# A change to a kernel

A Trainium2 kernel in raw Bass. Each change is traced through the code before it is run; then its result is given, and at the end why.

## The inputs

From the reference program:

~~~python
kernel_name = 'mk_adaln_d1_jaxref_r2_5b31fd'
~~~

The reference program's inputs, by name, type and shape:

~~~text
L0_attn_x: float32 [4, 2048, 512]
L0_attn_Wq: float32 [512, 512]
L0_attn_bq: float32 [512]
L0_attn_Wk: float32 [512, 512]
L0_attn_bk: float32 [512]
L0_attn_Wv: float32 [512, 512]
L0_attn_bv: float32 [512]
L0_attn_Wo: float32 [512, 512]
L0_attn_bo: float32 [512]
L0_ffn_w_gate: float32 [1408, 512]
L0_ffn_w_up: float32 [1408, 512]
L0_ffn_w_down: float32 [512, 1408]
L0_c: float32 [4, 512]
L0_wmod: float32 [512, 3072]
~~~

## The kernel

This version passes the check below. Parts that the changes do not touch are left out, as marked.

~~~python
from contextlib import ExitStack
import concourse.bass as bass
from concourse import mybir
ALU = mybir.AluOpType
ACT = mybir.ActivationFunctionType
AX = mybir.AxisListType
F32 = mybir.dt.float32
F16 = mybir.dt.float16
I32 = mybir.dt.int32
U32 = mybir.dt.uint32
P = 128
B, L, D = 4, 2048, 512
H, HD = 16, 32
BH = B * H
TOP = L // 5
NQ = TOP + TOP % 2
QT = -(-NQ // P)
# ... lines 18 to 20 left out
KC = D // P
FC = FF // P
TB = 4
N = TB * P
TILES = L // P
NT = B * TILES
KROWS = 3 * HD
# ... lines 28 to 41 left out
def need(eng, sem, value):
    if isinstance(value, int) and value <= 0:
        return
    eng.wait_ge(sem, value)
# ... lines 46 to 52 left out
class Memory:
    def __init__(self, nc, stack):
        self.nc, self.stack, self.used = nc, stack, []
    def sb(self, name, shape, dtype):
        return self.stack.enter_context(self.nc.sbuf_tensor(name, shape, dtype))
    def ps(self, name, shape):
        return self.stack.enter_context(self.nc.psum_tensor(name, shape, F32))
    def sem(self, name):
        self.used.append(self.nc.alloc_semaphore(name))
        return self.used[-1]
    def sems(self, name, n):
        return [self.sem(f"{name}{k}") for k in range(n)]
# ... lines 65 to 67 left out
def queries(nc, keep, io, scratch, con, proj, h_hi, h_lo):
    BLOCKS = B * L // N
    PER_B = L // N
    PROJ_IN = {2: 1, 6: 2, 9: 3}
    PROJ_AT = {5: 1, 8: 2, 11: 3}
    with ExitStack() as stack:
# ... lines 74 to 80 stand in the diff
        mv = m.sb("mv", [P, TB, 2], F32)
        rstd = m.sb("rstd", [P, TB], F32)
# ... lines 83 to 91 left out
        mm = [m.ps(f"q_mm{k}", [P, D]) for k in range(4)]
        nps = m.ps("nps", [P, N])
        pst = m.ps("p0_modT", [P, D])
# ... lines 95 to 97 left out
        c_silu, mod_ready, mod_done = keep.sem("c_silu"), keep.sem("mod_ready"), keep.sem("mod_done")
        modT_ready, modT_done = keep.sem("modT_ready"), keep.sem("modT_done")
# ... lines 100 to 112 left out
        with nc.Block() as block:
# ... lines 114 to 158 left out
            def _(pool):
                pool.memset(con["ident"][:, :], 0.0).then_inc(ident_done, 1)
                pool.wait_ge(ident_done, 1)
                pool.affine_select(out=con["ident"][:, :], in_=con["ident"][:, :], compare_op=ALU.not_equal, fill=1.0,
                                   base=0, pattern=[[-1, P]], channel_multiplier=1).then_inc(consts_ready, 1)
                pool.memset(half[:, :], -0.5).then_inc(half_set, 1)
                pool.wait_ge(half_set, 1)
                def inverse_deviation(n):
# ... lines 167 to 172 left out
                    pool.tensor_tensor(shift[:, :], mv[:, :, 0], rstd[:, :], ALU.mult).then_inc(var_eps, 1)
                    pool.wait_ge(var_eps, n * 3 + 3)
                    pool.tensor_scalar(shift[:, :], shift[:, :], -1.0, None, ALU.mult).then_inc(rstd_done, 1)
                def low_of_h(n):
                    for k in range(2):
                        half_of = slice(k * KC // 2, (k + 1) * KC // 2)
                        pool.wait_ge(hhi_done, n * 2 + k + 1)
# ... lines 180 to 187 stand in the diff
                    if n + 1 < BLOCKS:
                        low_of_h(n + 1)
            @block.vector
            def _(ve):
                def moments(n):
                    ve.wait_ge(x_loaded[n % 3], n // 3 * 16 + 16)
                    need(ve, mv_done, n)
                    for t in range(TB):
                        last = ve.bn_stats(stats[:, t, :], xt[n % 3][:, t, :])
                    last.then_inc(stats_done, 1)
                    ve.wait_ge(stats_done, n + 1)
                    need(ve, rstd_done, n)
                    for t in range(TB):
                        last = ve.bn_aggr(mv[:, t, :], stats[:, t, :])
                    last.then_inc(mv_done, 1)
                def low_of_weights(k):
                    ve.wait_ge(proj_hi, k + 1)
                    ve.scalar_tensor_tensor(out=proj[k][1][:, :, :], in0=wt[k % 2][:, :, :], scalar=W_UP,
                                            in1=proj[k][0][:, :, :], op0=ALU.mult, op1=ALU.subtract).then_inc(proj_lo, 1)
# ... lines 207 to 213 left out
                def norms(n):
                    ve.wait_ge(sq_done, n + 1)
                    need(ve, nrm_turned, n)
                    ve.tensor_reduce(nrm[:, :], sq[:, :, :].rearrange("p t (h r) -> p (t h) r", r=HD), AX.X,
                                     ALU.add).then_inc(nrm_done, 1)
                ve.wait_ge(consts_ready, 1)
                ve.tensor_copy(con["ident16"][:, :], con["ident"][:, :])
# ... lines 221 to 234 stand in the diff
                        moments(n + 2)
# ... lines 236 to 245 left out
            def _(act):
# ... lines 247 to 249 left out
                def center(n):
                    act.wait_ge(rstd_done, n + 1)
                    for t in range(TB):
                        last = act.activation(xt[n % 3][:, t, :], xt[n % 3][:, t, :], ACT.Identity, bias=shift[:, t:t + 1],
                                              scale=rstd[:, t:t + 1])
                    last.then_inc(xhat_done, 1)
# ... lines 256 to 274 left out
                def take_norms(n):
                    act.wait_ge(nrm_turned, n + 1)
                    need(act, nrm_stored, n * 16)
                    act.activation(nrmT[:, :], nps[0:H, :], ACT.Copy).then_inc(nrmT_done, 1)
                act.wait_ge(c_loaded, 16)
# ... lines 280 to 288 stand in the diff
                    if n >= 1:
# ... lines 290 to 302 left out
            def _(pe):
                def turn(n, chunks):
                    pe.wait_ge(xhat_done, n + 1)
                    for c in chunks:
                        need(pe, h_done, n * KC + c - 1)
                        for t in range(TB):
                            last = pe.transpose(tp[c % 2][:, t * P:(t + 1) * P], xt[n % 3][:, t, c * P:(c + 1) * P],
                                                con["ident"][:, :])
                        last.then_inc(h_turned, 1)
# ... lines 312 to 317 left out
                def query(n, t):
                    if t == 0:
                        pe.wait_ge(hlo_done, n * 2 + 2)
                    need(pe, q_done, n * TB - TB + t + 1)
                    for k in range(KC):
                        hi, lo = (s[n % 2][:, k, t * P:(t + 1) * P] for s in (h_hi, h_lo))
                        pe.matmul(mm[t][:, :], hi, wq_hi[:, k, :], start=k == 0, stop=False)
                        pe.matmul(mm[t][:, :], hi, wq_lo[:, k, :], start=False, stop=False)
                        last = pe.matmul(mm[t][:, :], lo, wq_hi[:, k, :], start=False, stop=k == KC - 1)
                    last.then_inc(q_ready, 1)
# ... lines 328 to 378 stand in the diff
    UNIT_IN = {2 * 8 + k - 1 if k else 1: k for k in range(UNITS)}
    with ExitStack() as stack:
# ... lines 381 to 384 left out
        v32 = m.sb("v32", [P, H, TB, VCOLS], F32)
        zeros = m.sb("zeros", [P, D], F32)
# ... lines 387 to 396 stand in the diff
        f_mg = m.sb("f_magic", [P, FF], F32)
        f_quant = m.sb("f_quant", [P, FF], F32)
        f_hi, f_lo = ([m.sb(f"f_{k}", [P, FC, P], F16),
                       spare[:, FF + at:FF + at + FF // 2].bitcast(F16).rearrange("p (c n) -> p c n", n=P)]
                      for k, at in (("hi", 0), ("lo", FF // 2)))
# ... lines 402 to 427 stand in the diff
        g_ps = [m.ps(f"g_ps{k}", [P, N]) for k in range(2)]
        bias_loaded, ones_set, zeros_set = keep.sem("bias_loaded"), keep.sem("ones_set"), keep.sem("zeros_set")
        h_in = keep.sems("h_in", 2)
# ... lines 431 to 433 left out
        wmod_in, mod2_ready, mod2_step, mod2_done, mod_stored = (
            keep.sems("wmod_in", 2), keep.sem("mod2_ready"), keep.sem("mod2_step"), keep.sem("mod2_done"), keep.sem("mod_stored"))
# ... lines 436 to 442 left out
        rows_set, list_step, marked = keep.sem("l_rows_set"), keep.sem("l_step"), keep.sem("l_marked")
        summed, taken, list_moved, list_in, list_turned = (keep.sem("l_summed"), keep.sem("l_taken"), keep.sem("l_moved"),
                                                           keep.sem("l_in"), keep.sem("l_turned"))
        (wk_hi, wk_lo), (wv_hi, wv_lo) = proj[1:3]
        o_blocks = scratch["o"].rearrange("b (j t p) d -> (b j) p t d", t=TB, p=P)
# ... lines 448 to 469 left out
        def last_unit(s, g):
            return UNIT_IN.get((s * GROUPS + g) // KC - 1)
        with nc.Block() as block:
            @block.sync
            def _(sp):
# ... lines 475 to 502 left out
                def store_keys(s):
                    b, j = divmod(ORDER[s], PER_B)
                    sp.wait_ge(klo_done, s + 1)
                    for part, t in ((0, k_hi), (1, k_lo)):
                        sp.dma_start(scratch["k"][part, b].rearrange("(c p) l -> p c l", p=P)[:, :, j * N:(j + 1) * N],
                                     t[:, :, :]).then_inc(k_stored, 16)
# ... lines 509 to 523 left out
                for k in range(2):
                    at = 2 * (k + 1) * D
                    sp.dma_start(work[k][:, :].rearrange("p (k n) -> p k n", k=KC),
                                 io["wmod"].rearrange("(k p) n -> p k n", p=P)[:, :, at:at + 2 * D]).then_inc(wmod_in[k], 16)
                sp.wait_ge(zeros_set, 1)
# ... lines 529 to 557 stand in the diff
            def _(pool):
                pool.iota(row_i[:, :, :], pattern=[[P, TILES], [0, QH]], base=0, channel_multiplier=1).then_inc(rows_set, 1)
# ... lines 560 to 562 left out
                def scale_unit(i):
                    n = columns(i)
                    pool.wait_ge(f_read, i + 1)
                    pool.tensor_tensor(blocks(f_quant[:, 0:n]), blocks(f_quant[:, 0:n]), per_block(f_scale[:, 0:n // BLK], n // BLK),
                                       ALU.mult).then_inc(f_done, 1)
                for s in range(BLOCKS):
                    if unit_at(s, 0) is not None:
                        scale_unit(unit_at(s, 0))
                    pool.wait_ge(khi_done, s + 1)
# ... lines 572 to 577 stand in the diff
                    n = columns(i)
                    nb = n // BLK
                    src, mg = f_src[i % 2][:, 0:n], f_mg[:, 0:n]
# ... lines 581 to 604 left out
                def low_of_unit(i, k):
                    if k < len(banks_of(i)):
                        c0, n = banks_of(i)[k]
                        ve.wait_ge(fhi_done, banks_before(i) + k + 1)
                        ve.scalar_tensor_tensor(out=f_lo[i % 2][:, c0:c0 + n, :],
                                                in0=bank_of(i, k)[:, 0:n * P].rearrange("p (c n) -> p c n", n=P),
                                                scalar=F_UP, in1=f_hi[i % 2][:, c0:c0 + n, :], op0=ALU.mult,
                                                op1=ALU.subtract).then_inc(flo_done, 1)
                def take_values(s, t):
                    if t == 0:
                        need(ve, v_stored, s * 16)
# ... lines 616 to 640 stand in the diff
                    ve.wait_ge(settled, k + 1)
                    ve.tensor_scalar(trial[:, :], best[:, :], 1 << (BITS - 1 - k), None, ALU.bitwise_or).then_inc(tried, 1)
                    ve.wait_ge(tried, k + 1)
                    ve.tensor_scalar(a[:, :], nrm[:, :], trial[:, :].bitcast(F32), None, ALU.is_ge, ALU.add,
                                     accum_out=count[:, :]).then_inc(counted, 1)
# ... lines 646 to 650 left out
                def rank(g):
# ... lines 652 to 671 left out
                    elif g == 6:
# ... lines 673 to 676 left out
                        ve.tensor_scalar(e[:, :], r[:, :], -1.0, None, ALU.add).then_inc(slot_done, 1)
                def codes():
                    for k in range(2):
                        ve.wait_ge(slot_turned, k + 1)
                        turned = g_ps[k][:, :].rearrange("p (t s h) -> p s t h", s=2, h=BH)
                        ve.tensor_copy(slotT[:, :, :].rearrange("p (s k t) h -> p s k t h", s=2, k=2)[:, :, k, :, :], turned)\
                          .then_inc(list_step, 1)
# ... lines 684 to 690 stand in the diff
                    ve.wait_ge(list_step, 6)
                    ve.tensor_scalar(low_i[:, :, :], low_i[:, :, :], LOW - 1, None, ALU.bitwise_and).then_inc(list_step, 1)
# ... lines 693 to 717 stand in the diff
                ve.memset(zeros[:, :], 0.0).then_inc(zeros_set, 1)
# ... lines 719 to 721 left out
                    ve.tensor_tensor(pair[:, k * BH:(k + 1) * BH], con["ident"][:, 0:BH], con["ident"][:, BH:P], ALU.add)\
                      .then_inc(pairs_set, 1)
                ve.memset(shift[:, 0:BH], 0.0).then_inc(pairs_set, 1)
                ve.tensor_copy(shift[:, BH:P], con["ident"][:, 0:BH]).then_inc(pairs_set, 1)
                ve.wait_ge(pairs_set, 5)
                ve.wait_ge(bias_loaded, 32)
                for s in range(BLOCKS):
                    for g in range(GROUPS):
# ... lines 730 to 732 left out
                            count_trial(k)
# ... lines 734 to 755 stand in the diff
                def high_of_unit(i, k):
                    if k < len(banks_of(i)):
                        c0, n = banks_of(i)[k]
                        act.wait_ge(f_turned, banks_before(i) + k + 1)
                        if k == 0 and i >= 2:
                            act.wait_ge(f_stored[i % 2], 16 * stores_through(i - 2))
# ... lines 762 to 771 stand in the diff
                        at = s * GROUPS + g
# ... lines 773 to 778 left out
                        if g == KC:
# ... lines 780 to 789 stand in the diff
                    for k in range(KC):
# ... lines 791 to 806 left out
                def turn_unit(i, k):
                    if k < len(banks_of(i)):
                        c0, n = banks_of(i)[k]
                        if k == 0:
                            pe.wait_ge(f_done, i + 1)
                            if i == 1:
                                pe.wait_ge(taken, PARTS)
# ... lines 814 to 817 left out
                        for c in range(n):
# ... lines 819 to 832 stand in the diff
                        pe.wait_ge(pairs_set, 5)
                    pe.wait_ge(counted, k + 1)
                    pe.matmul(c_ps[:, 0:1], pair[:, :], count[:, :], start=True, stop=True).then_inc(summed_up, 1)
                def offsets(g):
# ... lines 837 to 843 left out
                    elif g == 7:
                        pe.wait_ge(slot_done, 1)
                        for k in range(2):
                            for t in range(4):
                                at = (k * 4 + t) * P
# ... lines 849 to 867 stand in the diff
                for s in range(BLOCKS):
                    for g in range(GROUPS):
                        at = s * GROUPS + g
                        if g < KC:
# ... lines 872 to 890 stand in the diff
    FULL = 2 * (QT - 1)
    CH = FULL + 1
    HALF = L // 2
# ... lines 894 to 900 left out
# ... lines 901 to 908 stand in the diff
        q_max = [m.sb(f"q_max{u}", [KROWS, NQ], F16) for u in range(2)]
        q_exp = [m.sb(f"q_exp{u}", [KROWS + 2, NQ], F16) for u in range(2)]
# ... lines 911 to 914 left out
        zeros = m.sb("o_zeros", [P, D], F32)
# ... lines 916 to 926 left out
# ... lines 927 to 935 stand in the diff
# ... lines 936 to 938 left out
        o_done, o_turned, o_step, o_divided = (keep.sem("o_done"), keep.sem("o_turned"), keep.sem("o_step"),
# ... lines 940 to 946 stand in the diff
        k_d = [scratch["k"][part].rearrange("b (h r) l -> (b h) r l", r=HD) for part in range(2)]
        def rows_of(t, total=NQ):
            return min(P, total - t * P)
# ... lines 950 to 961 left out
        with nc.Block() as block:
# ... lines 963 to 1001 left out
            def in_turn(i, u, d):
# ... lines 1003 to 1005 left out
# ... lines 1006 to 1031 stand in the diff
                    if h % H == 0:
                        pool.wait_ge(o_zeroed, 16 * (L // N) * (h // H + 1))
                    for t in range(QT):
# ... lines 1035 to 1046 stand in the diff
                    scatter(h)
                for u in range(2):
                    pool.wait_ge(o_stored[u], 16 * QT * BH // 2)
            @block.vector
            def _(ve):
                ve.memset(k_exp[0][KROWS:KROWS + 2, :], 1.0).then_inc(kmax_ones, 1)
# ... lines 1053 to 1057 left out
                ident = con["ident"][:, :].rearrange("p (j r) -> p j r", r=HD)
                ve.tensor_reduce(group[:, :], ident, AX.X, ALU.add).then_inc(groups_set, 1)
                ve.tensor_reduce(same_row[:, :], con["ident"][:, :].rearrange("p (j r) -> p r j", r=HD), AX.X, ALU.add)\
# ... lines 1061 to 1328 left out
        TB = 4
# ... lines 1330 to 1438 left out
                def moments(t, t4):
                    ve.wait_ge(x2_done, t + 1)
                    ve.bn_stats(stats[:, :], x2[t4 % 4][:, :]).then_inc(fst_done, 1)
                    hold(ve, fst_done, t + 1, ve_held)
                    ve.bn_aggr(mv[:, :], stats[:, :]).then_inc(fmv_done, 1)
# ... lines 1444 to 1532 left out
                def modulate(t, b):
                    hold(pool, fmv_done, t + 1, pool_held)
                    pool.tensor_scalar(rstd[:, :], mv[:, 1:2], EPS, None, ALU.add).then_inc(fve_done, 1)
                    pool.wait_ge(fve_done, t + 1)
                    pool.tensor_tensor(rstd[:, :], rstd[:, :], half[:, :], ALU.pow).then_inc(frs_done, 1)
                    hold(pool, fxh_done, t + 1, pool_held)
                    pool.tensor_tensor(h[:, :], h[:, :], vec["cb"][:, b, :], ALU.mult).then_inc(cb_done, 1)
                    hold(pool, cb_done, t + 1, pool_held)
                    pool.tensor_tensor(h[:, :], h[:, :], vec["sb"][:, b, :], ALU.add).then_inc(h2_done, 1)
# ... lines 1542 to 1702 left out
def build(nc, io):
    with ExitStack() as top:
        keep = Memory(nc, top)
        def dram(name, shape, dtype):
            return nc.dram_tensor(name, shape, dtype, kind="Internal").ap()
        scratch = {
# ... lines 1709 to 1711 left out
            "q": dram("q_d", [B, L, D], F32),
            "k": dram("k_d", [2, B, D, L], F16),
# ... lines 1714 to 1720 stand in the diff
            "ident": keep.sb("ident", [P, P], F32),
            "ident16": keep.sb("ident16", [P, P], F16),
            "p_bias": keep.sb("p_bias", [P, 1], F32),
            "modT": keep.sb("modT", [P, 2, KC, B], F32),
            "c_silu": keep.sb("c_silu", [P, KC, B], F32),
            "chosen": keep.sb("chosen", [P, QT, BH], U32),
            "o_zeroed": keep.sem("o_zeroed"),
            "f_in": keep.sem("f_in"),
# ... lines 1729 to 1746 stand in the diff
        "w_up": "L0_ffn_w_up", "w_down": "L0_ffn_w_down", "cT": "L0_c", "wmod": "L0_wmod"}
_TURNED = ("wqT", "wkT", "wvT", "woT", "cT")
def kernel(**inputs):
# ... lines 1750 to 1754 left out
    arrays, io = {}, {}
# ... lines 1756 to 1763 left out
        io[name] = nc.dram_tensor(f"in_{name}", a.shape, _mybir.dt.from_np(a.dtype), kind="ExternalInput").ap()
# ... lines 1765 to 1768 left out
~~~

## The check

Each version is built for the chip and then run in the instruction-level simulator with its race detector on. The run must end, and the outputs must be finite and agree with the reference within bounds. A version can fail by a data race, a semaphore race, a deadlock, NaN or inf, wrong values, a read of memory that it has not written, or a refusal by the build. The simulator fills memory that was never written with NaN and refuses most reads of bytes that still belong to an earlier tile.

## Change 1, to the kernel above

~~~diff
--- before.py
+++ after.py
@@ -74,7 +74,7 @@
         m = Memory(nc, stack)
         cT = m.sb("cT", [P, KC, B], F32)
         wmod = m.sb("wmod", [P, KC, 2 * D], F32)
-        mods = m.sb("mods", [B, 2, D], F32)
+        mods = m.sb("mods", [32 + B, D], F32)
         wt = [m.sb(f"wt{u}", [P, KC, D], F32) for u in range(2)]
         xt = [m.sb(f"x{u}", [P, TB, D], F32) for u in range(3)]
         stats = m.sb("stats", [P, TB, 6], F32)
@@ -180,8 +180,8 @@
                         pool.tensor_tensor(h_lo[n % 2][:, half_of, :], h32[:, half_of, :], h_hi[n % 2][:, half_of, :],
                                            ALU.subtract).then_inc(hlo_done, 1)
                 inverse_deviation(0)
+                low_of_h(0)
                 inverse_deviation(1)
-                low_of_h(0)
                 for n in range(BLOCKS):
                     if n + 2 < BLOCKS:
                         inverse_deviation(n + 2)
@@ -221,14 +221,14 @@
                 ve.memset(con["p_bias"][:, :], P_LOG_UP)
                 moments(0)
                 ve.wait_ge(mod_ready, 1)
-                ve.tensor_copy(mods[:, 0, :], mm[0][0:B, :]).then_inc(mod_done, 1)
+                ve.tensor_copy(mods[0:B, :], mm[0][0:B, :]).then_inc(mod_done, 1)
+                ve.tensor_scalar(mods[32:32 + B, :], mm[1][32:32 + B, :], 1.0, None, ALU.add).then_inc(mod_done, 1)
+                ve.wait_ge(modT_ready, 1)
+                for s in range(2):
+                    ve.tensor_copy(con["modT"][:, s, :, :], (pst, nps)[s][:, 0:KC * B].rearrange("p (k b) -> p k b", k=KC))\
+                      .then_inc(modT_done, 1)
+                low_of_weights(0)
                 moments(1)
-                ve.wait_ge(mod_ready, 2)
-                ve.tensor_scalar(mods[:, 1, :], mm[1][0:B, :], 1.0, None, ALU.add).then_inc(mod_done, 1)
-                low_of_weights(0)
-                ve.wait_ge(modT_ready, 1)
-                ve.tensor_copy(con["modT"][:, :, :, :], pst[:, 0:2 * KC * B].rearrange("p (s k b) -> p s k b", s=2, k=KC))\
-                  .then_inc(modT_done, 1)
                 ve.wait_ge(bq_loaded, 16)
                 for n in range(BLOCKS):
                     if n + 2 < BLOCKS:
@@ -280,9 +280,9 @@
                 act.activation(con["c_silu"][:, :, :], cT[:, :, :], ACT.Silu).then_inc(c_silu, 1)
                 center(0)
                 high_of_weights(0)
+                act.wait_ge(modT_done, 2)
+                modulate(0, range(KC))
                 center(1)
-                act.wait_ge(modT_done, 1)
-                modulate(0, range(KC))
                 for n in range(BLOCKS):
                     if n + 1 < BLOCKS:
                         modulate(n + 1, range(0, 2))
@@ -328,51 +328,79 @@
                 pe.wait_ge(c_silu, 1)
                 for k in range(2):
                     pe.wait_ge(wmod_loaded[k], 16)
-                    for c in range(KC):
-                        last = pe.matmul(mm[k][0:B, :], con["c_silu"][:, c, :], wmod[:, c, k * D:(k + 1) * D],
+                for c in range(KC):
+                    for k in range(2):
+                        last = pe.matmul(mm[k][32 * k:32 * k + B, :], con["c_silu"][:, c, :], wmod[:, c, k * D:(k + 1) * D],
                                          start=c == 0, stop=c == KC - 1)
-                    last.then_inc(mod_ready, 1)
+                last.then_inc(mod_ready, 1)
                 pe.wait_ge(consts_ready, 1)
+                turn(0, range(0, 2))
                 pe.wait_ge(mod_done, 2)
                 for s in range(2):
+                    lanes = slice(32 * s, 32 * s + B)
                     for c in range(KC):
-                        at = (s * KC + c) * B
-                        last = pe.transpose(pst[:, at:at + B], mods[:, s, c * P:(c + 1) * P], con["ident"][0:B, 0:B])
+                        last = pe.transpose((pst, nps)[s][:, c * B:(c + 1) * B], mods[lanes, c * P:(c + 1) * P], con["ident"][lanes, lanes])
                 last.then_inc(modT_ready, 1)
-                turn(0, range(KC))
+                turn(0, range(2, KC))
                 pe.wait_ge(proj_lo, 1)
                 for n in range(BLOCKS):
-                    if n + 1 < BLOCKS:
-                        turn(n + 1, range(0, 2))
-                    query(n, 0)
-                    if n + 1 < BLOCKS:
-                        turn(n + 1, range(2, KC))
-                    query(n, 1)
+                    if n == 0:
+                        query(0, 0)
+                        turn(1, range(0, 2))
+                        query(0, 1)
+                        turn(1, range(2, KC))
+                    else:
+                        if n + 1 < BLOCKS:
+                            turn(n + 1, range(0, 2))
+                        query(n, 0)
+                        if n + 1 < BLOCKS:
+                            turn(n + 1, range(2, KC))
+                        query(n, 1)
                     if n >= 2:
                         turn_norms(n - 2)
                     query(n, 2)
                     query(n, 3)
                 for n in (BLOCKS - 2, BLOCKS - 1):
                     turn_norms(n)
-def keys_values(nc, keep, io, scratch, con, proj, h_hi, h_lo):
+def queries_of(t):
+    return min(P, NQ - t * P)
+def fetch_queries(pool, scratch, con, early, h):
+    q_rows = scratch["q"].rearrange("b l (h r) -> (b l h) r", r=HD)
+    u = h % 2
+    need(pool, early["q_cut"], h - 1)
+    for t in range(QT):
+        n = queries_of(t)
+        pool.indirect_dma_start(early["q_sel"][u][0:n, t, :], None, q_rows,
+                                bass.IndirectOffsetOnAxis(ap=con["chosen"][0:n, t, h:h + 1], axis=0))\
+            .then_inc(early["q_in"][u], 16)
+def cut_queries(pool, early, h):
+    u = h % 2
+    sel, split = early["q_sel"][u], early["q_split"][u]
+    pool.wait_ge(early["q_in"][u], (h // 2 + 1) * 16 * QT)
+    need(pool, early["q_turned"], h - 1)
+    pool.tensor_copy(split[:, :, 0:2 * HD].rearrange("p t (k r) -> p t k r", k=2),
+                     sel[:, :, :].unsqueeze(2).to_broadcast([P, QT, 2, HD])).then_inc(early["q_high"], 1)
+    pool.wait_ge(early["q_high"], h + 1)
+    pool.tensor_tensor(split[:, :, 2 * HD:3 * HD], sel[:, :, :], split[:, :, 0:HD], ALU.subtract).then_inc(early["q_cut"], 1)
+def keys_values(nc, keep, io, scratch, con, proj, h_hi, h_lo, early):
     BLOCKS = B * L // N
     PER_B = L // N
     ORDER = [BLOCKS - 2, BLOCKS - 1] + list(range(BLOCKS - 2))
     GROUPS = 2 * KC
     BITS = 31
     W = L // 2
-    LOW = 64
+    LOW = 32
+    LOW_BITS = 5
     HIGH = -(-NQ // LOW)
-    QUARTERS = 4
-    QH = BH // QUARTERS
-    HALF = LOW // 2
-    PARTS = 2 * QUARTERS
+    PARTS = 8
+    QH = BH // PARTS
+    SLOTS = HIGH * LOW
     CHOOSE = GROUPS
-    MODS_AT = {GROUPS + 1: 2, GROUPS + 3: 3, 2 * GROUPS + 1: 4, 2 * GROUPS + 3: 5}
+    MODS = 2 * GROUPS + 1
     RANK = 5 * GROUPS
     MARK = 6 * GROUPS + 1
     SUM = MARK + 2
-    LIST = 8 * GROUPS + 3
+    LIST = SUM + 2 * PARTS + 5
     GATE_UNITS = FF // P
     UNITS = GATE_UNITS + B
     F_STEPS = 7
@@ -387,10 +415,10 @@
         spare = m.sb("t_spare", [P, 3 * W], F32)
         bv = m.sb("bv", [P, D], F32)
         bk = m.sb("bk", [P, KC], F32)
-        mods = m.sb("mods2", [B, 4, D], F32)
-        sgn = m.sb("sgn", [B, D], F32)
-        mag = m.sb("mag", [B, D], F32)
-        raw = m.sb("raw", [B, D], F32)
+        mods = m.sb("mods2", [P, D], F32)
+        sgn = m.sb("sgn", [P, D], F32)
+        mag = m.sb("mag", [P, D], F32)
+        raw = m.sb("raw", [P, D], F32)
         work = [m.sb(f"work{u}", [P, 2 * KC * D], F32) for u in range(2)]
         f_src = [m.sb("f_src", [P, FF], F32), spare[:, 0:FF]]
         f_amax, f_scale, f_inv = (m.sb(f"f_{k}", [P, FF // BLK], F32) for k in ("amax", "scale", "inv"))
@@ -402,26 +430,26 @@
         nrm, a, e = (spare[:, k * W:(k + 1) * W] for k in range(3))
         r = m.sb("t_r", [P, W], F32)
         ones = m.sb("t_ones", [P, W], F32)
-        pair = m.sb("t_pair", [P, P], F32)
+        pair = m.sb("t_pair", [P, P], F16)
         shift = m.sb("t_shift", [P, P], F32)
         best = m.sb("t_best", [P, 1], I32)
         trial = m.sb("t_trial", [P, 1], I32)
-        count = m.sb("t_count", [P, 1], F32)
+        count = m.sb("t_count", [P, 1], F16)
         enough = m.sb("t_enough", [P, 1], I32)
         left = m.sb("t_left", [P, 1], F32)
         slotT = m.sb("l_slotT", [P, TILES, BH], F32)
         high_i = m.sb("l_high_i", [P, TILES, BH], I32)
         low_i = m.sb("l_low_i", [P, TILES, BH], I32)
-        high = m.sb("l_high", [P, QUARTERS, TILES, QH], F16)
-        low = m.sb("l_low", [P, QUARTERS, TILES, QH], F16)
+        high = m.sb("l_high", [P, PARTS, TILES, QH], F16)
+        low = m.sb("l_low", [P, PARTS, TILES, QH], F16)
         row_i = m.sb("l_row_i", [P, TILES, QH], I32)
         row = m.sb("l_row", [P, TILES, QH], F16)
         base_i = m.sb("l_base_i", [P, BH], I32)
         base = m.sb("l_base", [P, BH], F32)
         row_at = [m.sb(f"l_row_at{u}", [P, TILES, HIGH, QH], F16) for u in range(2)]
-        low_at = [w[:, :].bitcast(F16).rearrange("p (c t h) -> p c t h", c=HALF, t=TILES) for w in work]
-        blocks_of = m.sb("l_blocks", [HIGH * QH, QUARTERS, QH, LOW], F16)
-        lists = m.sb("l_lists", [BH, HIGH * LOW], F16)
+        low_at = [w[:, 0:LOW * TILES * QH // 2].bitcast(F16).rearrange("p (c t h) -> p c t h", c=LOW, t=TILES) for w in work]
+        blocks_of = m.sb("l_blocks", [HIGH * QH, PARTS, QH, LOW], F16)
+        lists = m.sb("l_lists", [BH, SLOTS], F16)
         mm = [m.ps(f"mm{k}", [P, D]) for k in range(4)]
         f_ps = m.ps("f_ps", [P, N])
         c_ps = m.ps("c_ps", [P, N])
@@ -529,29 +557,30 @@
                 for s in range(BLOCKS):
                     next_unit(s, 0)
                     done_unit(s, 0)
-                    if s == 7:
+                    if s == 6:
                         load_unit(1)
                     next_unit(s, KC)
-                    if 8 <= s < 8 + PER_B:
-                        sp.dma_start(o_blocks[s - 8], zeros[:, :].unsqueeze(1).to_broadcast([P, TB, D]))\
+                    if 1 <= s < 1 + PER_B:
+                        sp.dma_start(o_blocks[s - 1], zeros[:, :].unsqueeze(1).to_broadcast([P, TB, D]))\
                           .then_inc(con["o_zeroed"], 16)
-                    store_keys(s)
-                    if s == 3:
-                        sp.wait_ge(mod2_done, 4)
-                        sp.dma_start(scratch["mod"][:, 2:6, :], mods[:, :, :]).then_inc(mod_stored, 16)
-                    if s * GROUPS < SUM + PARTS <= (s + 1) * GROUPS:
+                    if s * GROUPS < SUM + 2 * PARTS <= (s + 1) * GROUPS:
                         sp.wait_ge(taken, PARTS)
                         for h in range(QH):
                             sp.dma_start(list_blocks[h], blocks_of[h:HIGH * QH:QH, :, h, :]).then_inc(list_moved, 16)
                         sp.wait_ge(list_moved, 16 * QH)
                         sp.dma_start(lists[:, :], scratch["list"]).then_inc(list_in, 16)
+                    store_keys(s)
+                    if s == 3:
+                        sp.wait_ge(mod2_done, 4)
+                        for n in range(4):
+                            sp.dma_start(scratch["mod"][:, 2 + n, :], mods[32 * n:32 * n + B, :]).then_inc(mod_stored, 16)
                     done_unit(s, KC)
                     if s + 2 < BLOCKS:
                         load_h(s + 2)
                     store_values(s)
                 sp.wait_ge(k_stored, 32 * BLOCKS)
                 sp.wait_ge(v_stored, 16 * BLOCKS)
-                sp.wait_ge(mod_stored, 16)
+                sp.wait_ge(mod_stored, 16 * 4)
                 for u in range(2):
                     sp.wait_ge(f_stored[u], 16 * stores_through(UNITS - 1 - (UNITS - 1 - u) % 2))
             @block.gpsimd
@@ -572,6 +601,15 @@
                     pool.tensor_tensor(k_lo[:, :, :], k32[:, :, :], k_hi[:, :, :], ALU.subtract).then_inc(klo_done, 1)
                     if unit_at(s, KC) is not None:
                         scale_unit(unit_at(s, KC))
+                    if s * GROUPS < LIST + 2 * GROUPS <= (s + 1) * GROUPS:
+                        for u in range(2):
+                            pool.memset(early["q_sel"][u][:, :, :], 0.0).then_inc(early["q_zero"], 1)
+                        pool.wait_ge(early["q_zero"], 2)
+                        pool.wait_ge(early["listed"], 2)
+                        for u in range(2):
+                            fetch_queries(pool, scratch, con, early, u)
+                        for u in range(2):
+                            cut_queries(pool, early, u)
             @block.vector
             def _(ve):
                 def quantise(i, step):
@@ -616,25 +654,26 @@
                     ve.wait_ge(v_ready, s * TB + t + 1)
                     ve.scalar_tensor_tensor(out=v32[:, :, t, 0:HD], in0=heads_of(mm[t][:, :]), scalar=1.0 / W_UP,
                                             in1=heads_of(bv[:, :]), op0=ALU.mult, op1=ALU.add).then_inc(v_done, 1)
-                def take_mod(k):
-                    n = k - 2
-                    ve.wait_ge(mod2_ready, n + 1)
-                    src = g_ps[n % 2][0:B, :]
-                    if k == 3:
-                        ve.tensor_copy(mods[:, n, :], src).then_inc(mod2_done, 1)
-                    elif k == 4:
-                        ve.tensor_scalar(mods[:, n, :], src, 1.0, None, ALU.add).then_inc(mod2_done, 1)
+                def take_mod(n):
+                    if n == 0:
+                        ve.wait_ge(mod2_ready, 1)
+                    lanes = slice(32 * n, 32 * n + B)
+                    src, out = g_ps[0][lanes, :], mods[lanes, :]
+                    if n == 1:
+                        ve.tensor_copy(out, src).then_inc(mod2_done, 1)
+                    elif n == 2:
+                        ve.tensor_scalar(out, src, 1.0, None, ALU.add).then_inc(mod2_done, 1)
                     else:
                         at = 4 * (n // 3)
-                        ve.tensor_scalar(sgn[:, :], src, 0.0, 0.5, ALU.is_ge, ALU.subtract).then_inc(mod2_step, 1)
-                        ve.tensor_copy(raw[:, :], src).then_inc(mod2_step, 1)
+                        ve.tensor_scalar(sgn[lanes, :], src, 0.0, 0.5, ALU.is_ge, ALU.subtract).then_inc(mod2_step, 1)
+                        ve.tensor_copy(raw[lanes, :], src).then_inc(mod2_step, 1)
                         ve.wait_ge(mod2_step, at + 2)
-                        ve.scalar_tensor_tensor(out=mag[:, :], in0=raw[:, :], scalar=-1.0, in1=raw[:, :], op0=ALU.mult,
-                                                op1=ALU.max).then_inc(mod2_step, 1)
+                        ve.scalar_tensor_tensor(out=mag[lanes, :], in0=raw[lanes, :], scalar=-1.0, in1=raw[lanes, :],
+                                                op0=ALU.mult, op1=ALU.max).then_inc(mod2_step, 1)
                         ve.wait_ge(mod2_step, at + 3)
-                        ve.tensor_scalar(mag[:, :], mag[:, :], 0.25, 2.0, ALU.max, ALU.mult).then_inc(mod2_step, 1)
+                        ve.tensor_scalar(mag[lanes, :], mag[lanes, :], 0.25, 2.0, ALU.max, ALU.mult).then_inc(mod2_step, 1)
                         ve.wait_ge(mod2_step, at + 4)
-                        ve.tensor_tensor(mods[:, n, :], sgn[:, :], mag[:, :], ALU.mult).then_inc(mod2_done, 1)
+                        ve.tensor_tensor(out, sgn[lanes, :], mag[lanes, :], ALU.mult).then_inc(mod2_done, 1)
                 def count_trial(k):
                     if k == 0:
                         ve.wait_ge(nrm_loaded, 32)
@@ -684,7 +723,7 @@
                     ve.wait_ge(list_step, 2)
                     ve.tensor_copy(low_i[:, :, :], slotT[:, :, :]).then_inc(list_step, 1)
                     ve.wait_ge(list_step, 3)
-                    ve.tensor_scalar(high_i[:, :, :], low_i[:, :, :], 6, None, ALU.arith_shift_right).then_inc(list_step, 1)
+                    ve.tensor_scalar(high_i[:, :, :], low_i[:, :, :], LOW_BITS, None, ALU.arith_shift_right).then_inc(list_step, 1)
                     ve.wait_ge(rows_set, 1 + B)
                     ve.tensor_copy(row[:, :, :], row_i[:, :, :]).then_inc(list_step, 1)
                     ve.tensor_copy(base[:, :], base_i[:, :]).then_inc(list_step, 1)
@@ -693,25 +732,25 @@
                     ve.wait_ge(list_step, 7)
                     for part, whole in ((high, high_i), (low, low_i)):
                         ve.tensor_copy(part[:, :, :, :].rearrange("p q t h -> p t q h"),
-                                       whole[:, :, :].rearrange("p t (q h) -> p t q h", q=QUARTERS)).then_inc(list_step, 1)
+                                       whole[:, :, :].rearrange("p t (q h) -> p t q h", q=PARTS)).then_inc(list_step, 1)
                     ve.wait_ge(list_step, 9)
-                def mark(p):
-                    q, s = divmod(p, 2)
-                    need(ve, summed, p - 1)
-                    if s == 0:
+                def mark(p, step):
+                    if step == 0:
+                        need(ve, summed, p - 1)
                         for c in range(HIGH):
-                            ve.scalar_tensor_tensor(out=row_at[q % 2][:, :, c, :], in0=high[:, q, :, :], scalar=float(c),
+                            ve.scalar_tensor_tensor(out=row_at[p % 2][:, :, c, :], in0=high[:, p, :, :], scalar=float(c),
                                                     in1=row[:, :, :], op0=ALU.is_equal, op1=ALU.mult)
-                    for c in range(HALF):
-                        made = ve.tensor_scalar(low_at[p % 2][:, c, :, :], low[:, q, :, :], float(s * HALF + c), None, ALU.is_equal)
-                    made.then_inc(marked, 1)
+                    else:
+                        for c in range(LOW):
+                            made = ve.tensor_scalar(low_at[p % 2][:, c, :, :], low[:, p, :, :], float(c), None, ALU.is_equal)
+                        made.then_inc(marked, 1)
                 def rows_of_tokens():
                     ve.wait_ge(list_turned, 1)
                     turned = c_ps[:, 0:QT * BH].rearrange("p (t h) -> p t h", h=BH)
                     ve.scalar_tensor_tensor(out=con["chosen"][:, 0:QT - 1, :], in0=turned[:, 0:QT - 1, :], scalar=float(H),
-                                            in1=base[:, :].unsqueeze(1).to_broadcast([P, QT - 1, BH]), op0=ALU.mult, op1=ALU.add)
+                                            in1=base[:, :].unsqueeze(1).to_broadcast([P, QT - 1, BH]), op0=ALU.mult, op1=ALU.add).then_inc(early["listed"], 1)
                     ve.scalar_tensor_tensor(out=con["chosen"][0:LOW, QT - 1, :], in0=turned[0:LOW, QT - 1, :], scalar=float(H),
-                                            in1=base[0:LOW, :], op0=ALU.mult, op1=ALU.add)
+                                            in1=base[0:LOW, :], op0=ALU.mult, op1=ALU.add).then_inc(early["listed"], 1)
                 ve.memset(v32[:, :, :, HD:VCOLS], 1.0).then_inc(ones_set, 1)
                 ve.wait_ge(ones_set, 1)
                 ve.sem_inc(v_done, TB)
@@ -734,22 +773,24 @@
                         if unit_at(s, g) is not None:
                             for step in (2 * (g % KC), 2 * (g % KC) + 1):
                                 quantise(unit_at(s, g), step)
-                        if g % KC and last_unit(s, g) is not None:
-                            low_of_unit(last_unit(s, g), g % KC - 1)
-                        if at - 1 in MODS_AT:
-                            take_mod(MODS_AT[at - 1])
+                        if g % KC >= 2 and last_unit(s, g) is not None:
+                            low_of_unit(last_unit(s, g), g % KC - 2)
+                        if 0 < at - MODS <= 4:
+                            take_mod(at - MODS - 1)
                         if g > KC:
                             take_values(s, g - KC - 1)
                         if 0 <= at - RANK < GROUPS:
                             rank(at - RANK)
                         if at == MARK - 1:
                             codes()
-                        if 0 <= at - MARK < PARTS:
-                            mark(at - MARK)
+                        if 0 <= at - MARK < 2 * PARTS:
+                            mark(*divmod(at - MARK, 2))
                         if at == LIST + 1:
                             rows_of_tokens()
                         if 0 <= k < BITS:
                             keep_trial(k)
+                        if g % KC == KC - 1 and last_unit(s, g) is not None:
+                            low_of_unit(last_unit(s, g), 2)
                     take_values(s, TB - 1)
             @block.scalar
             def _(act):
@@ -762,10 +803,9 @@
                         act.activation(f_hi[i % 2][:, c0:c0 + n, :], bank_of(i, k)[:, 0:n * P].rearrange("p (c n) -> p c n", n=P),
                                        ACT.Copy, scale=F_UP).then_inc(fhi_done, 1)
                 def take_sums(p):
-                    q, s = divmod(p, 2)
                     act.wait_ge(summed, p + 1)
-                    act.activation(blocks_of[:, q, :, s * HALF:(s + 1) * HALF],
-                                   g_ps[p % 2][0:HIGH * QH, :].rearrange("p (l h) -> p h l", h=QH), ACT.Copy).then_inc(taken, 1)
+                    act.activation(blocks_of[:, p, :, :], g_ps[p % 2][0:HIGH * QH, 0:LOW * QH].rearrange("p (l h) -> p h l", h=QH),
+                                   ACT.Copy).then_inc(taken, 1)
                 act.wait_ge(bias_loaded, 32)
                 for s in range(BLOCKS):
                     for g in range(GROUPS):
@@ -780,10 +820,10 @@
                             act.wait_ge(k_done, s * KC + KC)
                             need(act, k_stored, s * 32)
                             act.activation(k_hi[:, :, :], k32[:, :, :], ACT.Copy).then_inc(khi_done, 1)
-                        if last_unit(s, g) is not None:
-                            high_of_unit(last_unit(s, g), g % KC)
-                        if 0 <= at - SUM < PARTS:
-                            take_sums(at - SUM)
+                        if g % KC and last_unit(s, g) is not None:
+                            high_of_unit(last_unit(s, g), g % KC - 1)
+                        if 0 <= at - SUM < 2 * PARTS and (at - SUM) % 2 == 0:
+                            take_sums((at - SUM) // 2)
             @block.tensor
             def _(pe):
                 def three(out, s_hi, s_lo, m_hi, m_lo):
@@ -819,14 +859,14 @@
                             last = pe.transpose(bank_of(i, k)[:, c * P:(c + 1) * P], f_quant[:, (c0 + c) * P:(c0 + c + 1) * P],
                                                 con["ident"][:, :])
                         last.then_inc(f_turned, 1)
-                def modulation(k):
-                    n = k - 2
-                    pe.wait_ge(wmod_in[n // 2], 16)
-                    need(pe, mod2_done, n - 1)
+                def modulations():
+                    for k in range(2):
+                        pe.wait_ge(wmod_in[k], 16)
                     for c in range(KC):
-                        at = (c * 2 + n % 2) * D
-                        last = pe.matmul(g_ps[n % 2][0:B, :], con["c_silu"][:, c, :], work[n // 2][:, at:at + D],
-                                         start=c == 0, stop=c == KC - 1)
+                        for n in range(4):
+                            at = (c * 2 + n % 2) * D
+                            last = pe.matmul(g_ps[0][32 * n:32 * n + B, :], con["c_silu"][:, c, :], work[n // 2][:, at:at + D],
+                                             start=c == 0, stop=c == KC - 1)
                     last.then_inc(mod2_ready, 1)
                 def add_halves(k):
                     if k == 0:
@@ -849,19 +889,18 @@
                                 last = pe.transpose(g_ps[k][:, t * P:(t + 1) * P], e[:, at:at + P], con["ident"][:, :])
                             last.then_inc(slot_turned, 1)
                 def list_sums(p):
-                    q, s = divmod(p, 2)
                     pe.wait_ge(marked, p + 1)
                     if p < 2:
                         pe.wait_ge(list_step, 2)
                     need(pe, taken, p - 1)
                     for t in range(TILES):
-                        last = pe.matmul(g_ps[p % 2][0:HIGH * QH, :], row_at[q % 2][:, t, :, :], low_at[p % 2][:, :, t, :],
+                        last = pe.matmul(g_ps[p % 2][0:HIGH * QH, 0:LOW * QH], row_at[p % 2][:, t, :, :], low_at[p % 2][:, :, t, :],
                                          start=t == 0, stop=t == TILES - 1)
                     last.then_inc(summed, 1)
                 def turn_lists():
                     pe.wait_ge(list_in, 16)
                     for t in range(QT):
-                        n = min(P, HIGH * LOW - t * P)
+                        n = min(P, SLOTS - t * P)
                         last = pe.matmul(c_ps[0:n, t * BH:(t + 1) * BH], lists[:, t * P:t * P + n], con["ident16"][0:BH, 0:BH],
                                          start=True, stop=True)
                     last.then_inc(list_turned, 1)
@@ -872,19 +911,19 @@
                             keys(s, g)
                         else:
                             values(s, g - KC)
-                        if last_unit(s, g) is not None:
-                            turn_unit(last_unit(s, g), g % KC)
-                        if at in MODS_AT:
-                            modulation(MODS_AT[at])
+                        if g % KC and last_unit(s, g) is not None:
+                            turn_unit(last_unit(s, g), g % KC - 1)
+                        if at == MODS:
+                            modulations()
                         if 0 <= at - CHOOSE < BITS:
                             add_halves(at - CHOOSE)
                         if 0 <= at - RANK < GROUPS:
                             offsets(at - RANK)
-                        if 0 <= at - SUM < PARTS:
-                            list_sums(at - SUM)
+                        if 0 <= at - SUM < 2 * PARTS and (at - SUM) % 2 == 0:
+                            list_sums((at - SUM) // 2)
                         if at == LIST:
                             turn_lists()
-def attend(nc, keep, scratch, con, ffn):
+def attend(nc, keep, scratch, con, ffn, early):
     STEPS = 8
     PER = TILES // STEPS
     PB = 4
@@ -901,8 +940,7 @@
     CHUNKS_AT = {0: ((1, 3), (1, 4)), 2: ((1, 5), (1, 6)), 4: ((2, 0), (2, 1)), 6: ((2, 2),)}
     with ExitStack() as stack:
         m = Memory(nc, stack)
-        q_sel = [m.sb(f"q_sel{u}", [P, QT, HD], F32) for u in range(2)]
-        q_split = [m.sb(f"q_split{u}", [P, QT, KROWS], F16) for u in range(2)]
+        q_split, q_cut, q_turned = (early[k] for k in ("q_split", "q_cut", "q_turned"))
         k_max = [m.sb(f"k_max{u}", [KROWS, L], F16) for u in range(2)]
         k_exp = [m.sb(f"k_exp{u}", [KROWS + 2, L], F16) for u in range(2)]
         v_tok = [m.sb(f"v_tok{u}", [P, TILES, VCOLS], F32) for u in range(2)]
@@ -927,9 +965,8 @@
         ps_out = m.ps("ps_out", [P, 512])
         ps_misc = m.ps("ps_misc", [P, 512])
         kmax_ones, o_pad, top_zero, zeros_set = keep.sem("k_ones"), keep.sem("o_pad"), keep.sem("top_zero"), keep.sem("o_zeros_set")
-        q_zero, q_in, q_high, q_cut = keep.sem("q_zero"), keep.sems("q_in", 2), keep.sem("q_high"), keep.sem("q_cut")
         km_in, ke_in, v_in = keep.sems("km_in", 2), keep.sems("ke_in", 2), keep.sems("v_in", 2)
-        q_turned, qsel_done = keep.sem("q_turned"), keep.sem("qsel_done")
+        qsel_done = keep.sem("qsel_done")
         max_ready, max_done, top_step, top_done = (keep.sem("max_ready"), keep.sem("max_done"), keep.sem("top_step"),
                                                    keep.sem("top_done"))
         rows_ready, rows_done = keep.sem("rows_ready"), keep.sem("rows_done")
@@ -940,7 +977,6 @@
                                                keep.sem("o_divided"))
         o_stored = keep.sems("o_stored", 2)
         o_zeroed = con["o_zeroed"]
-        q_rows = scratch["q"].rearrange("b l (h r) -> (b l h) r", r=HD)
         o_rows = scratch["o"].rearrange("b l (h r) -> (b l h) r", r=HD)
         o_blocks = scratch["o"].rearrange("b (j t p) d -> b j p t d", t=TB, p=P)
         v_d = scratch["v"].rearrange("b h p t r -> (b h) p t r")
@@ -1006,26 +1042,6 @@
                 return (h + (2 - (u + d) % 2)) * 8
             @block.gpsimd
             def _(pool):
-                for u in range(2):
-                    pool.memset(q_sel[u][:, :, :], 0.0).then_inc(q_zero, 1)
-                pool.wait_ge(q_zero, 2)
-                def fetch(h):
-                    u = h % 2
-                    need(pool, q_cut, h - 1)
-                    for t in range(QT):
-                        n = rows_of(t)
-                        pool.indirect_dma_start(q_sel[u][0:n, t, :], None, q_rows,
-                                                bass.IndirectOffsetOnAxis(ap=con["chosen"][0:n, t, h:h + 1], axis=0))\
-                            .then_inc(q_in[u], 16)
-                def cut(h):
-                    u = h % 2
-                    pool.wait_ge(q_in[u], (h // 2 + 1) * 16 * QT)
-                    need(pool, q_turned, h - 1)
-                    pool.tensor_copy(q_split[u][:, :, 0:2 * HD].rearrange("p t (k r) -> p t k r", k=2),
-                                     q_sel[u][:, :, :].unsqueeze(2).to_broadcast([P, QT, 2, HD])).then_inc(q_high, 1)
-                    pool.wait_ge(q_high, h + 1)
-                    pool.tensor_tensor(q_split[u][:, :, 2 * HD:3 * HD], q_sel[u][:, :, :], q_split[u][:, :, 0:HD], ALU.subtract)\
-                        .then_inc(q_cut, 1)
                 def scatter(h):
                     u = h % 2
                     pool.wait_ge(o_divided, h + 1)
@@ -1035,12 +1051,11 @@
                         n = rows_of(t, TOP)
                         pool.indirect_dma_start(o_rows, bass.IndirectOffsetOnAxis(ap=con["chosen"][0:n, t, h:h + 1], axis=0),
                                                 o_rows_of[u][0:n, t, :], None).then_inc(o_stored[u], 16)
-                fetch(0)
-                fetch(1)
                 for h in range(BH):
-                    cut(h)
+                    if h >= 2:
+                        cut_queries(pool, early, h)
                     if h + 2 < BH:
-                        fetch(h + 2)
+                        fetch_queries(pool, scratch, con, early, h + 2)
                     if h >= 4:
                         scatter(h - 4)
                 for h in range(BH - 4, BH):
@@ -1714,7 +1729,7 @@
             "h": dram("h_d", [2, B * L // N, P, KC, N], F16),
             "v": dram("v_d", [B, H, P, TILES, VCOLS], F32),
             "nrm": dram("nrm_d", [B, H, L], F32),
-            "list": dram("list_d", [BH, -(-NQ // 64) * 64], F16),
+            "list": dram("list_d", [BH, -(-NQ // 32) * 32], F16),
             "o": dram("o_d", [B, L, D], F32),
         }
         con = {
@@ -1729,18 +1744,25 @@
             "held": {e: keep.sem(f"{e}_held") for e in ("ve", "pool", "act", "sp")},
         }
         wo = tuple(keep.sb(f"wo_{k}", [P, KC, D], F16) for k in ("hi", "lo"))
+        early_q = {
+            "q_sel": [keep.sb(f"q_sel{u}", [P, QT, HD], F32) for u in range(2)],
+            "q_split": [keep.sb(f"q_split{u}", [P, QT, KROWS], F16) for u in range(2)],
+            "q_in": keep.sems("q_in", 2),
+        }
+        for name in ("q_zero", "q_high", "q_cut", "q_turned", "listed"):
+            early_q[name] = keep.sem(name)
         with ExitStack() as early:
             e = Memory(nc, early)
             proj = [tuple(e.sb(f"{w}_{k}", [P, KC, D], F16) for k in ("hi", "lo")) for w in ("wq", "wk", "wv")] + [wo]
             h_hi, h_lo = ([e.sb(f"h_{k}{u}", [P, KC, N], F16) for u in range(2)] for k in ("hi", "lo"))
             queries(nc, e, io, scratch, con, proj, h_hi, h_lo)
-            keys_values(nc, e, io, scratch, con, proj, h_hi, h_lo)
+            keys_values(nc, e, io, scratch, con, proj, h_hi, h_lo, early_q)
             e.clear_sems()
         ffn = {
             "gu": [[keep.sb(f"gu{part}{w}", [P, KC, FF], F16) for w in range(2)] for part in range(2)],
             "dn": [keep.sb(f"dn{part}", [P, FC, D], F16) for part in range(2)],
         }
-        attend(nc, keep, scratch, con, ffn)
+        attend(nc, keep, scratch, con, ffn, early_q)
         feed_forward(nc, keep, io, scratch, con, proj, ffn)
 _INS = {"x": "L0_attn_x", "wqT": "L0_attn_Wq", "wkT": "L0_attn_Wk", "wvT": "L0_attn_Wv", "woT": "L0_attn_Wo",
         "bq": "L0_attn_bq", "bk": "L0_attn_bk", "bv": "L0_attn_bv", "bo": "L0_attn_bo", "w_gate": "L0_ffn_w_gate",
~~~

### Trace

1. Hunks in diff order.
 - `queries`: `mods` becomes `[32 + B, D]`; pool runs `low_of_h(0)` before `inverse_deviation(1)`; on vector and scalar the block-0 work precedes `moments(1)` and `center(1)`. The first modulation goes to `mm[0][0:4]` and `mm[1][32:36]`; its transposes go to `pst` and `nps`; `modT_done` now reaches 2.
 - `fetch_queries` and `cut_queries` become module functions over `early`.
 - `keys_values` constants: LOW 32, PARTS 8, QH 8, MODS, LIST, SLOTS. `mods`, `sgn`, `mag`, `raw` become `[P, D]`; `pair` and `count` become F16; list buffers are reshaped.
 - Sync: `load_unit(1)` at s 6, zero stores at s 1 to 4, list move before `store_keys`, four mod stores. Pool: early fetch and cut.
 - Vector, scalar, tensor: `take_mod`, `mark`, `take_sums`, `list_sums`, and the unit steps one group later.
 - `attend` loses its fetch and cut bodies; `build` allocates `early_q` in `keep`.

2. First modulation. Both 16-counts of `wmod_loaded` are waited for, then c runs 0 to 3 for both k, and only the final matmul increments `mod_ready`. The Trainium skill's TensorE page says MATMULs complete in program order, so value 1 covers `mm[0]` too. The two groups are in different banks. Vector reads `mm[1][32:36]` into `mods[32:36]`, giving `mod_done` 2. For s=1 the transpose takes `mods` and `ident` both at partition 32. The row tiles 0 and 32 write different banks, `pst` and `nps`, which avoids a row-tile collision.

3. Does the new start-up order close a cycle? PE `turn(0, range(0, 2))` needs `xhat_done` 1 and `h_done` -1 and 0. Vector then copies mods (2), PE raises `modT_ready`, and vector raises `modT_done` to 2. Scalar's `modulate(0, range(KC))` supplies `h_done` 1 for `turn(0, range(2, KC))`. `low_of_weights(0)` needs `proj_hi` 1, from scalar before its `modT_done` wait. Pool's `low_of_h(0)` needs only modulate(0). `inverse_deviation(1)` then needs `mv_done` 2 from `moments(1)`, and `center(1)` follows. PE runs `query(0, 0)` before `turn(1, ...)`; its wait is `hlo_done` 2, independent of block 1. No cycle.

4. `nps` is later written by `turn_norms(0)` at n=2. Vector's read of `nps` precedes `modT_done` 2, hence modulate(0), hence the h data PE waited for. Ordered.

5. Sizes. TOP is 409, NQ 410, QT 4, HIGH 13, SLOTS 416, QH 8. `row_at[u][:, t, :, :]` has 104 columns and `low_at[u][:, :, t, :]` has 256. Output `[0:104, 0:256]` fits a bank. `work[:, 0:2048]` in F32 holds 4096 F16, equal to 32·16·8. The shift of 5 and mask of 31 match LOW. The last turn has n = 416 - 384 = 32, equal to `chosen[0:LOW, QT - 1]`; fetch uses 26 rows. Token rows reach 2047, exact in F16. The DRAM list is `[BH, 416]`. The move `blocks_of[h:104:8, :, h, :]` is `[13, 8, 32]`; `list_blocks` is defined in lines left out.

6. Mark schedule: MARK 49, SUM 51, GROUPS 8. Part p writes `row_at` at 49+2p and `low_at` at 50+2p, and `list_sums(p)` runs at 51+2p. p=0: `marked` 1. p=2: `need(ve, summed, 1)` frees slot 0. p=7: marks at 63 and 64, sum and take at 65. `need(pe, taken, p - 1)` frees the same-parity `g_ps`. For p<2, `list_step` 2 covers the reads by `codes`. No slot is overwritten.

7. List transfer: 64 < 67 <= 72 selects s=8. Sync waits `taken` 8, which scalar supplies at 65, s=8 g=1, and that needs nothing from sync's later `store_keys(8)`. `turn_lists` at 72 waits `list_in` 16. Vector reads `c_ps` at 73. Does a quantised unit use `c_ps` meanwhile? `bank_of` is left out. Previously no semaphore marked the end of `rows_of_tokens`, while `turn_unit(1, 0)` waits for `taken`, which points to `g_ps`; this cannot be settled further.

8. `modulations()` at 17 fills `g_ps[0]` at partitions 0, 32, 64, 96 with interleaved groups. Can one start flag clear another's partial? The Trainium skill's PSUM page limits the cleared region to the bank and the written quadrants, and each n owns one quadrant. Legal, and the sums survive. `take_mod(0..3)` at 18 to 21 uses `mod2_step` 2,3,4 then 6,7,8 and reaches `mod2_done` 4. Sync waits for that at s=3, and its four stores match `16 * 4`. The next printed write of `g_ps[0]`, at 47, waits `slot_done`, issued by vector at 46, after its reads.

9. `load_unit(1)` at s=6 writes `spare[:, 0:2 * D]`, over `nrm`. Has vector finished rank? Rank occupies 40 to 47, all s=5. Sync has passed `store_values(5)`; its wait is in lines left out, but storing s=5 values needs `take_values(5, 3)`, issued after group 47. The last use of `e` by PE lies from float 2048 on, outside the source region if FF is at most 2048. Closed as far as printed.

10. Unit steps: turn and high of k at g%4 = k+1; low of k=0,1 at 2,3 and k=2 at the end of 3. That low waits for `fhi_done` from the same group, after `keep_trial`, and no printed PE step in that group waits on it. How `quantise` protects `f_quant` and which banks rotate are left out.

11. `count` as F16: each partition counts at most W=1024 ones, exact in F16, and the engine computes in FP32. `pair` and `count` now agree in dtype, and the product accumulates in FP32. Does the builder accept an F16 `accum_out` with add? Nothing printed refuses or permits it; the Trainium skill does not say. `offsets` may also use `pair` in lines left out. This is the main open refusal risk.

12. Early queries: 80 < 88 <= 88 gives s=10. Memsets give `q_zero` 2; `listed` 2 came at 73. Each fetch adds 4·16=64, and `cut_queries` waits 64 for h 0 and 1. `q_high` and `q_cut` reach 2. In `attend`, h=0 fetches 2 with `q_cut` >= 1 already met; h=2 waits `q_in[0]` 128 and `q_turned` 1; h=63 waits `q_in[1]` 32·64. These semaphores sit in `keep`, so `e.clear_sems()` does not touch them. `q_sel` rows past 26 are zeroed before the full read.

13. Space: early buffers add 1024 + 1536 = 2560 bytes. `queries` saves 2048 on `mods`; `keys_values` shrinks through `mods2` and `l_blocks`. `feed_forward` carries the 2560, and its total cannot be formed.

14. Weighing: no printed line yields a race, cycle or wrong index. The riskiest new access is the early fetch of `chosen`, closed by `pool.wait_ge(early["listed"], 2)`. The remaining risks are the F16 accumulator and hidden users of `pair` and of the banks. A pass is forecast.

Verdict before the run: it passes the check (chance of passing: 66 in 100).

### Result

The version passed the check. It also gave the right result on a Trainium2 chip.

## Why change 1 passed

A near version failed with a data race:

~~~text
PsumBankConflict: PSUM bank conflict (core 0): PE WRITE(p0_modT) and the earlier PE WRITE(p0_modT) both use PSUM bank 7, partitions 0-31, and nothing orders them: the earlier instruction is PE instruction #20 and engine PE is only synchronized with PE instructions through #8. PSUM collision: two Tensor Engine matmuls from different row tiles (stationary operands at SBUF partitions 0 and 32, tiling mode 32x128) write the same PSUM bank quadrant (partitions 0-127 and 0-127) without ordering. The PE array runs different row tiles of one tiling mode concurrently; on trn2 this is NRT error 1004 (PSUM_COLLISION) at 4 or more fp32 columns per matmul and silently wrong sums at 1-2 columns.
[cut]
~~~

From that version to this one:

~~~diff
--- before.py
+++ after.py
@@ -225,6 +225,7 @@
                 ve.tensor_scalar(mods[32:32 + B, :], mm[1][32:32 + B, :], 1.0, None, ALU.add).then_inc(mod_done, 1)
                 ve.wait_ge(modT_ready, 1)
-                ve.tensor_copy(con["modT"][:, :, :, :], pst[:, 0:2 * KC * B].rearrange("p (s k b) -> p s k b", s=2, k=KC))\
-                  .then_inc(modT_done, 1)
+                for s in range(2):
+                    ve.tensor_copy(con["modT"][:, s, :, :], (pst, nps)[s][:, 0:KC * B].rearrange("p (k b) -> p k b", k=KC))\
+                      .then_inc(modT_done, 1)
                 low_of_weights(0)
                 moments(1)
@@ -280,5 +281,5 @@
                 center(0)
                 high_of_weights(0)
-                act.wait_ge(modT_done, 1)
+                act.wait_ge(modT_done, 2)
                 modulate(0, range(KC))
                 center(1)
@@ -339,6 +340,5 @@
                     lanes = slice(32 * s, 32 * s + B)
                     for c in range(KC):
-                        at = (s * KC + c) * B
-                        last = pe.transpose(pst[:, at:at + B], mods[lanes, c * P:(c + 1) * P], con["ident"][lanes, lanes])
+                        last = pe.transpose((pst, nps)[s][:, c * B:(c + 1) * B], mods[lanes, c * P:(c + 1) * P], con["ident"][lanes, lanes])
                 last.then_inc(modT_ready, 1)
                 turn(0, range(2, KC))
~~~

The weakest place is the modulation transposes. `mods` now keeps its two halves at partitions 0 and 32, so `mods[lanes, ...]` and `con["ident"][lanes, lanes]` put the s=0 and s=1 transposes on row tiles 0 and 32, each writing 128 partitions.

The message for the near version names two PE writes of `p0_modT` in bank 7, stationary operands at partitions 0 and 32. There both halves went to `pst[:, at:at + B]`: disjoint columns, same bank, and nothing between the two PE writes. Here `(pst, nps)[s]` gives each row tile its own 2 KiB bank, so no ordering is needed.

The rule stands in the message and in the Trainium skill's PSUM page: different row tiles may not access one bank at the same time, and software must order them. Each transpose writes B = 4 fp32 columns, which the message puts at error 1004; the near version on a chip is not run.

The reader follows the split: vector copies from both banks, and scalar waits `modT_done` 2. `nps` is free for `turn_norms(0)` because that copy precedes `modT_done` 2, then `modulate(0, ...)` and the h data PE waits for. Before the change both halves of `mods` began at partition 0, so all eight transposes used one row tile.

The trace in hindsight. The forecast was right. Step 2 decided it: it placed the s=1 operands at partition 32 and closed the collision with the separate banks `pst` and `nps`. Step 4 closed the later reuse of `nps`.

Recounted: `q_sel` and `q_split` add 1024 + 1536 = 2560 bytes, and 13·32 = 416 slots.

Steps 7, 9, 10 and 11 rested partly on left-out lines: `bank_of`, `store_values`, `quantise`, `offsets`. The result settles step 11's doubt, since the build accepts the F16 `accum_out`, and step 13's, since space suffices. It reports no conflict for steps 7, 9 and 10. Step 14 named the fetch of `chosen` as the riskiest access; the near version's fault was at step 2's place.

To carry over. When small PE operands move to another 32-partition start, check whether their row tiles differ and whether unordered matmuls or transposes from them write one PSUM bank; disjoint columns do not help, while a bank per row tile does.
